# A change to a kernel

A Trainium2 kernel in raw Bass. Each change is traced through the code before it is run; then its result is given, and at the end why.

## The inputs

The reference program's inputs, by name, type and shape:

~~~text
x: float32 [4, 512, 512]
fside_BxSx1_0: float32 [4, 512, 1]
cond_2048: float32 [4, 512]
L1_cond_ada_w: float32 [512, 3072]
L1_cond_ada_b: float32 [3072]
L1_cond_qkv_w: float32 [512, 6144]
L1_cond_qkv_b: float32 [6144]
L1_cond_out_w: float32 [2048, 512]
L1_cond_out_b: float32 [512]
L1_cond_ffn_w1: float32 [512, 2048]
L1_cond_ffn_b1: float32 [2048]
L1_cond_ffn_w2: float32 [2048, 512]
L1_cond_ffn_b2: float32 [512]
~~~

## The kernel

This version passes the check below. Parts that the changes do not touch are left out, as marked.

~~~python
from contextlib import ExitStack
import numpy as np
import concourse.bass as bass
from concourse import mybir
F32 = mybir.dt.float32
F32R = mybir.dt.float32r
I32 = mybir.dt.int32
U16 = mybir.dt.uint16
BF16 = mybir.dt.bfloat16
F16 = mybir.dt.float16
ALU = mybir.AluOpType
ACT = mybir.ActivationFunctionType
AX = mybir.AxisListType
P = 128
B, T, D = 4, 512, 512
H, DH = 16, 128
F = 2048
KTOP = 5120
EPS = 1e-6
SCALE = DH ** -0.5
C = D // P
NT = T // P
KC = F // P
HALF = 1024
QUAD = 4
NHALF = 48
NQKV = 24
NUNIT = 12
STEPS = 32
LEVEL = 16
NCOUNT = T * T // P // 2
EXACT = "counts up to 2048 are exact in float16"
FIRST_TOTAL = 5
HEAD_STEPS = H - 1 - FIRST_TOTAL
TOP_BIT = float(1 << (LEVEL - 1))
COLS = {}
_at = 0
for _name, _n in (("bq", H), ("bk", H), ("bv", H), ("ob", C), ("b1", KC), ("b2", C),
                  ("ada_b", 6 * C), ("s", B * NT), ("cond", C * B)):
    COLS[_name] = (_at, _at + _n)
    _at += _n
NCOLS = _at
def bisection_slots():
    places = [("out", u, r) for u in range(1, 4) for r in range(4)][1:-1]
    places += [("mlp_in", u, r) for u in range(4) for r in range(4) if (u or r == 3) and (u == 0 or r)]
    places += [("mlp_out", u, r) for u in range(4) for r in range(4)]
    del places[LEVEL - HEAD_STEPS]
    return {place: HEAD_STEPS + n for n, place in enumerate(places[:STEPS - HEAD_STEPS])}
SLOTS = bisection_slots()
RANK_SLOT = ("mlp_out", 1, 0)
LN1_SLOT = ("mlp_out", 3, 1)
ADA_STEP = 8
def places():
    place = {}
    for q in range(QUAD):
        for j in range(2):
            place[v_half(q, j)] = (0, j)
    for h in range(H):
        place[qk_half(h)] = (1, h % 2)
    for n in range(NQKV, NHALF):
        place[n] = ((n - NQKV) // 2 % 2, n % 2)
    return place
def v_half(q, j):
    return j if q == 0 else 4 + 6 * (q - 1) + j
def qk_half(h):
    if h < 2:
        return 2 + h
    if h < 14:
        return 4 + 6 * ((h - 2) // 4) + 2 + (h - 2) % 4
    return 22 + h - 14
PLACE = places()
def block_kernel(nc, x, cond, weights, ada_w, cols, out):
    ctx = ExitStack()
    with ctx:
        here = [(nc.sbuf_base + 31) // 32 * 32]
        def at(name, shape, dt, offset):
            return nc.alloc_sbuf_tensor_at(name, shape, dt, offset=offset)
        def room(nbytes):
            offset = here[0]
            here[0] += (nbytes + 31) // 32 * 32
            assert here[0] <= nc.sbuf_usable_end, here[0]
            return offset
        def new(name, shape, dt):
            n = 4 if dt in (F32, F32R, I32) else 2
            for s in shape[1:]:
                n *= s
            return at(name, shape, dt, room(n))
        xm = new("xm", [P, NT, D], F32)
# ... lines 89 to 109 left out
        yT = at("yT", [P, C, T], F32, v_at)
# ... lines 111 to 120 left out
        halves = new("halves", [P, P], F16)
        before = new("before", [P, P], F16)
        ada = new("ada", [P, 6 * C, B], F32)
        ada1 = new("ada1", [P, 2 * C], F32)
        ada2 = new("ada2", [P, 4 * C], F32)
# ... lines 126 to 145 left out
        cnt_s = new("cnt_s", [P, 1], F16)
        n_gt = new("n_gt", [P, 1], F16)
        n_eq = new("n_eq", [P, 1], F16)
        need = new("need", [P, 1], F32)
        rank0 = new("rank0", [P, 1], F32)
        def col(name, i):
            return small[:, COLS[name][0] + i:COLS[name][0] + i + 1]
        bank = [ctx.enter_context(nc.psum_tensor(f"bank{i}", [P, 512], F32)) for i in range(8)]
        def total(step):
            return bank[7 if step < HEAD_STEPS else 3]
        def sem(name):
            return ctx.enter_context(nc.semaphore(name))
        small_in, ada_in, xn_in, tb_in = sem("small_in"), sem("ada_in"), sem("xn_in"), sem("tb_in")
        xr_in = sem("xr_in")
        raw_in = [sem("raw_in0"), sem("raw_in1")]
        ident_zero, consts_ready = sem("ident_zero"), sem("consts_ready")
        w_hi, w_ready = sem("w_hi"), sem("w_ready")
        ada_done = sem("ada_done")
        q_done, k_done, v_done, pv_done = sem("q_done"), sem("k_done"), sem("v_done"), sem("pv_done")
        q_hi, k_hi, v_hi, o_hi = sem("q_hi"), sem("k_hi"), sem("v_hi"), sem("o_hi")
        q_lo, k_lo, v_lo, o_lo = sem("q_lo"), sem("k_lo"), sem("v_lo"), sem("o_lo")
        scores, nbias_ready, exp_done, prob_ready = (sem("scores"), sem("nbias_ready"),
                                                     sem("exp_done"), sem("prob_ready"))
        pt_done, pt_hi, pt_lo = sem("pt_done"), sem("pt_hi"), sem("pt_lo")
        y_done, y_gated, y_back = sem("y_done"), sem("y_gated"), sem("y_back")
# ... lines 171 to 173 left out
        y2_done, y2_gated, y2_back, out_ready = (sem("y2_done"), sem("y2_gated"), sem("y2_back"),
                                                 sem("out_ready"))
        xmax_ready, xexp_done, adj_ready, diag_done = (sem("xmax_ready"), sem("xexp_done"),
                                                       sem("adj_ready"), sem("diag_done"))
        cand_ready, counted_v, counted_s, total_ready = (sem("cand_ready"), sem("counted_v"),
                                                         sem("counted_s"), sem("total_ready"))
# ... lines 180 to 183 left out
        W_CREDIT = 2
        STORE_CREDIT = 16
# ... lines 186 to 189 left out
        def seq(view, b):
            return view[b] if isinstance(b, int) else view[bass.ds(b, 1)].rearrange("a p n -> (a p) n")
        def wait_apart(eng, signal, value):
            eng.wait_ge(signal, value)
            eng.sem_inc(waits_met, 1)
        def w_wait(eng, b, n):
            eng.wait_ge(w_ready, b * NHALF + (n + 1 + W_CREDIT))
        @block.sync
        def _(sp):
            pairs = weights.rearrange("(m s) p n -> m s p n", s=2)
            def load_halves(b, lo, hi):
                with sp.Fori(lo // 2, hi // 2) as m:
                    for slot in range(2):
                        wait_apart(sp, w_ready, b * NHALF + m * 2 + (slot + W_CREDIT - 1))
                        src = pairs[bass.ds(m, 1), slot].rearrange("a p n -> (a p) n")
                        sp.dma_start(wraw[:, slot, :], src).then_inc(raw_in[slot], 16)
            def load_x(b):
                sp.dma_start(rank, seq(x_seq, b)).then_inc(xn_in, 16)
                row = cond[b:b + 1, :] if isinstance(b, int) else cond[bass.ds(b, 1), :]
                sp.dma_start(tb[:, :], row.to_broadcast([P, T])).then_inc(tb_in, 16)
            def load_x_again(b):
                sp.dma_start(xr[:, :, :].rearrange("p i d -> p (i d)"), seq(x_seq, b)).then_inc(xr_in, 16)
            def store(b):
                wait_apart(sp, out_ready, b + 1)
                sp.dma_start(seq(out_seq, b), x2[:, :, :].rearrange("p i d -> p (i d)"))\
                    .then_inc(out_stored, 16)
            def sequence(b, first=False, last=False):
                load_halves(b, 0, 4)
                if not first:
                    store(b - 1)
                load_halves(b, 4, 8)
                if not last:
                    wait_apart(sp, xm_ready, b + 1)
                    load_x(b + 1)
                load_halves(b, 8, NQKV + 6)
                if not last:
                    wait_apart(sp, pt_done, b * (H * NT) + H * NT)
                    load_x_again(b + 1)
                load_halves(b, NQKV + 6, NHALF)
            sp.sem_inc(out_stored, STORE_CREDIT)
            load_x(0)
            load_x_again(0)
            sp.dma_start(small[:, :], cols).then_inc(small_in, 16)
            for c in range(C):
                sp.dma_start(adaw[:, c, :], ada_w[c * P:(c + 1) * P, :]).then_inc(ada_in, 16)
            sequence(0, first=True)
            with sp.Fori(1, B - 1) as b:
                sequence(b)
            sequence(B - 1, last=True)
            store(B - 1)
            sp.wait_ge(out_stored, 16 * B + STORE_CREDIT)
        @block.gpsimd
        def _(pool):
            minus_inf = pool.to_reg(float("-inf"))
            nc.gpsimd.memset(ident[:, :], 0.0).then_inc(ident_zero, 1)
            nc.gpsimd.memset(ones[:, :], 1.0).then_inc(ident_zero, 1)
            nc.gpsimd.memset(halves[:, :], 0.5).then_inc(consts_ready, 1)
            pool.wait_ge(ident_zero, 2)
            nc.gpsimd.affine_select(out=ident[:, :], in_=ident[:, :], compare_op=ALU.not_equal, fill=1.0,
# ... lines 249 to 252 left out
            def clear_diagonal(t):
                wait_apart(pool, adj_ready, t + 1)
                nc.gpsimd.affine_select(out=adj[:, :, :], in_=adj[:, :, :], compare_op=ALU.not_equal,
                                        fill=minus_inf, base=0, pattern=[[-1, NT], [1, T]],
                                        channel_multiplier=-NT).then_inc(diag_done, 1)
            def split_lo(b, n):
                region, half = PLACE[n]
                span = slice(half * HALF, (half + 1) * HALF)
                pool.wait_ge(w_hi, b * NHALF + (n + 1))
                nc.gpsimd.tensor_tensor(w[:, region, 1, span], wraw[:, n % 2, :],
                                        w[:, region, 0, span].bitcast(F32), ALU.subtract)\
                    .then_inc(w_ready, 1)
            def sequence(b, last=False):
                for n in range(NHALF):
                    if n == qk_half(5) and not last:
                        clear_diagonal(b + 1)
                    split_lo(b, n)
# ... lines 270 to 274 left out
        def _(act_e):
            def topk_exp(t):
                act_e.wait_ge(xmax_ready, t + 1)
                for i in range(NT):
                    ins = nc.scalar.activation(adj[:, i, :], adj[:, i, :], ACT.Exp, bias=nxmax[:, i:i + 1],
                                               accum_out=nxsum[:, i:i + 1])
                ins.then_inc(xexp_done, 1)
            def topk_count(t, step):
                src = keys16[:, NCOUNT:, 1] if step < LEVEL else low[:, NCOUNT:]
                act_e.wait_ge(cand_ready, t * STEPS + (step + 1))
                with nc.allow_low_precision(reason=EXACT):
                    nc.scalar.activation(passed_s[:, :], src, ACT.Sign, bias=ncand[:, :],
                                         accum_out=cnt_s[:, :]).then_inc(counted_s, 1)
            def ln_root(k):
                act_e.wait_ge(var_ready, k + 1)
                nc.scalar.activation(std[:, :], var[:, :], ACT.Sqrt).then_inc(std_ready, 1)
            def ln_hi(k, shift, scale1):
                for c in range(C):
                    act_e.wait_ge(zt_done, k * C + (c + 1))
                    nc.scalar.activation(xT[:, 0, c, :], bank[c][:, :], ACT.Identity,
                                         bias=shift[:, c:c + 1], scale=scale1[:, c:c + 1]).then_inc(xt_hi, 1)
            def split_hi(b, n, freed, count):
                region, half = PLACE[n]
                act_e.wait_ge(freed, count)
                act_e.wait_ge(raw_in[n % 2], b * (16 * NHALF // 2) + 16 * (n // 2 + 1))
                nc.scalar.copy(w[:, region, 0, half * HALF:(half + 1) * HALF], wraw[:, n % 2, :])\
                    .then_inc(w_hi, 1)
            def split_v(b, q):
                for j in range(2):
                    if q:
                        split_hi(b, v_half(q, j), v_done, b * H + QUAD * q)
                    else:
                        split_hi(b, v_half(q, j), y2_done, b * C + (Y2_CREDIT - 1))
            def split_qk(b, h):
                if h >= 2:
                    split_hi(b, qk_half(h), k_done, b * H + (h - 1))
                else:
                    split_hi(b, qk_half(h), y2_done, b * C + Y2_CREDIT)
            def split_unit(b, u):
                for half in range(2):
                    n = NQKV + 2 * u + half
                    if u == 0:
                        split_hi(b, n, v_done, b * H + H)
                    elif u == 1:
                        split_hi(b, n, k_done, b * H + H)
                    elif u < 6:
                        split_hi(b, n, y_done, b * C + (u - 1))
                    elif u < 10:
                        split_hi(b, n, f_done, b * KC + 4 * (u - 5))
                    else:
                        split_hi(b, n, y2_done, b * C + (Y2_CREDIT + u - 9))
            def v_part(b, idx):
                act_e.wait_ge(v_done, b * H + (idx + 1))
                if idx == QUAD:
                    act_e.wait_ge(out_stored, b * 16 + STORE_CREDIT)
                bk = bank[4 + idx] if idx < 4 else bank[7]
                nc.scalar.copy(v[:, (idx // 4) % 2, 0, idx % 4, :], bk[:, :]).then_inc(v_hi, 1)
            def qk_part(b, h):
                act_e.wait_ge(q_done, b * H + (h + 1))
                nc.scalar.activation(qk[:, 0, 0, :], bank[4][:, :], ACT.Identity, bias=col("bq", h))\
                    .then_inc(q_hi, 1)
                act_e.wait_ge(k_done, b * H + (h + 1))
                nc.scalar.activation(qk[:, 1, 0, :], bank[5][:, :], ACT.Identity, bias=col("bk", h))\
                    .then_inc(k_hi, 1)
            def head(b, h, last):
                for i in range(NT):
                    act_e.wait_ge(nbias_ready, b * (H * NT) + (h * NT + i + 1))
                    nc.scalar.activation(prob[:, i, :], bank[i][:, :], ACT.Exp, bias=nbias[:, i:i + 1],
                                         scale=SCALE, accum_out=rowsum[:, i:i + 1]).then_inc(exp_done, 1)
                if h + 1 < H:
                    qk_part(b, h + 1)
                if h + 2 < H:
                    split_qk(b, h + 2)
                elif h == 14:
                    split_unit(b, 1)
                for j in range(NT):
                    act_e.wait_ge(pt_done, b * (H * NT) + (h * NT + j + 1))
                    nc.scalar.copy(probT[:, 0, j, :], bank[j][:, :]).then_inc(pt_hi, 1)
                if h + QUAD < H:
                    v_part(b, h + QUAD)
                    if h in (3, 7):
                        split_v(b, h // QUAD + 2)
                if h == 1 and not last:
                    topk_exp(b + 1)
                if FIRST_TOTAL <= h + 1 < H and not last:
                    topk_count(b + 1, h + 1 - FIRST_TOTAL)
                if h == 13:
                    split_unit(b, 0)
                act_e.wait_ge(pv_done, b * H + (h + 1))
                nc.scalar.activation(act[:, 0, h, :], bank[6][:, :], ACT.Identity, bias=col("bv", h))\
                    .then_inc(o_hi, 1)
            def sequence(b, last=False):
                split_qk(b, 0)
                split_qk(b, 1)
                for idx in range(QUAD):
                    v_part(b, idx)
                split_v(b, 1)
                qk_part(b, 0)
                for h in range(H):
                    head(b, h, last)
                def next_count(place):
                    step = SLOTS.get(place)
                    if not last and step is not None and step + 1 < STEPS:
                        topk_count(b + 1, step + 1)
                split_unit(b, 2)
                for u in range(1, 4):
                    for r in range(4):
                        next_count(("out", u, r))
                    split_unit(b, u + 2)
                ln_root(b * 2 + 1)
                ln_hi(b * 2 + 1, ada2[:, C:2 * C], ada2[:, 2 * C:3 * C])
                for f in range(KC):
                    next_count(("mlp_in", f // 4, f % 4))
                    act_e.wait_ge(f_done, b * KC + (f + 1))
                    if f >= 4:
                        act_e.wait_ge(h_lo, b * KC + (f - 3))
                    nc.scalar.activation(tmp[:, f % 4, :], bank[4 + f % 4][:, :], ACT.Gelu,
                                         bias=col("b1", f)).then_inc(g_done, 1)
                    nc.scalar.activation(act[:, 0, f, :], bank[4 + f % 4][:, :], ACT.Gelu,
                                         bias=col("b1", f)).then_inc(h_hi, 1)
                    if f % 4 == 3:
                        split_unit(b, 4 + f // 4 + 2)
                for u in range(4):
                    for r in range(4):
                        next_count(("mlp_out", u, r))
                    if u < 2:
                        split_unit(b, 8 + u + 2)
                        if u == 1 and not last:
                            ln_root(b * 2 + 2)
                    elif u == 2 and not last:
                        split_v(b + 1, 0)
                if not last:
                    ln_hi(b * 2 + 2, ada1[:, 0:C], ada1[:, C:2 * C])
# ... lines 408 to 418 left out
        def _(dve):
            V = nc.vector
            def count(t, step):
                src = keys16[:, :NCOUNT, 1] if step < LEVEL else low[:, :NCOUNT]
                with nc.allow_low_precision(reason=EXACT):
                    V.tensor_scalar(passed_v, src, cand[:, :], None, op0=ALU.is_ge, op1=ALU.add,
                                    accum_out=cnt_v[:, :]).then_inc(counted_v, 1)
            def start_level(t, step):
                V.memset(cand[:, :], TOP_BIT)
                V.memset(bit[:, :], TOP_BIT)
                V.memset(nhbit[:, :], -TOP_BIT / 2)
                V.memset(ncand[:, :], 0.5 - TOP_BIT).then_inc(cand_ready, 1)
                dve.drain()
                count(t, step)
            def topk_rowmax(t):
                dve.wait_ge(xn_in, t * 16 + 16)
                V.tensor_reduce(nxmax[:, :], adj[:, :, :], AX.X, ALU.max, negate=True).then_inc(xmax_ready, 1)
                src = small[:, COLS["s"][0]:COLS["s"][1]].rearrange("p (b i) -> p b i", b=B)
                V.tensor_copy(scur[:, :], src[:, t, :] if isinstance(t, int) else
                              src[:, bass.ds(t, 1), :].rearrange("p a i -> p (a i)"))
# ... lines 439 to 445 left out
            def topk_adj(t):
                dve.drain()
                dve.wait_ge(tb_in, t * 16 + 16)
                for i in range(NT):
                    ins = V.scalar_tensor_tensor(adj[:, i, :], tb[:, :], scur[:, i:i + 1], adj[:, i, :],
                                                 ALU.mult, ALU.mult)
                ins.then_inc(adj_ready, 1)
            def topk_keys(t, lo, hi):
                if lo == 0:
# ... lines 455 to 461 left out
            def topk_step(t, step):
                topk_move(t, step)
                if step % LEVEL != LEVEL - 1:
                    count(t, step + 1)
            def topk_move(t, step):
                dve.wait_ge(total_ready, t * STEPS + (step + 1))
                V.tensor_scalar(step_up[:, :], total(step)[:, 0:1], float(KTOP - P * NCOUNT // 2) - 0.5, bit[:, :],
                                ALU.is_gt, ALU.mult)
                dve.drain()
                V.scalar_tensor_tensor(cand[:, :], step_up[:, :], nhbit[:, :], cand[:, :], ALU.add, ALU.add)
                dve.drain()
                if step % LEVEL != LEVEL - 1:
                    V.tensor_scalar(ncand[:, :], cand[:, :], -1.0, 0.5, ALU.mult, ALU.add).then_inc(cand_ready, 1)
                    V.tensor_scalar(bit[:, :], bit[:, :], 0.5, None, ALU.mult)
                    V.tensor_scalar(nhbit[:, :], nhbit[:, :], 0.5, None, ALU.mult)
                    return
                V.tensor_scalar(found[:, :], cand[:, :], -0.5, None, ALU.add)
                dve.drain()
                if step < LEVEL:
                    V.tensor_scalar(low[:, :], keys16[:, :, 1], found[:, :], float(1 << 17),
                                    ALU.subtract, ALU.mult)
                    dve.drain()
                    V.tensor_tensor(low[:, :], low[:, :], keys16[:, :, 0], ALU.add)
                    dve.drain()
                    start_level(t, step + 1)
                else:
                    with nc.allow_low_precision(reason=EXACT):
                        V.tensor_scalar(eqm[:, :], low[:, :], found[:, :], None, op0=ALU.is_equal, op1=ALU.add,
                                        accum_out=n_eq[:, :])
                        V.tensor_scalar(gtm[:, :], low[:, :], found[:, :], None, op0=ALU.is_gt, op1=ALU.add,
                                        accum_out=n_gt[:, :]).then_inc(ties_counted, 1)
            def topk_mask(t):
# ... lines 494 to 507 left out
                dve.drain()
            def row_stats(src, part, lo, hi):
                for i in range(NT):
                    V.bn_stats(stats[:, i, part, :], src[:, i, lo:hi])
# ... lines 512 to 539 left out
            def v_part(b, idx):
                dve.wait_ge(v_hi, b * H + (idx + 1))
                bk = bank[4 + idx] if idx < 4 else bank[7]
                V.tensor_tensor(v[:, (idx // 4) % 2, 1, idx % 4, :], bk[:, :],
                                v[:, (idx // 4) % 2, 0, idx % 4, :].bitcast(F32), ALU.subtract).then_inc(v_lo, 1)
            def biased_lo(dst, src, bias, hi):
                return V.scalar_tensor_tensor(dst, src, bias, hi.bitcast(F32), ALU.add, ALU.subtract)
            def qk_part(b, h):
                dve.wait_ge(q_hi, b * H + (h + 1))
                biased_lo(qk[:, 0, 1, :], bank[4][:, :], col("bq", h), qk[:, 0, 0, :]).then_inc(q_lo, 1)
                dve.wait_ge(k_hi, b * H + (h + 1))
                biased_lo(qk[:, 1, 1, :], bank[5][:, :], col("bk", h), qk[:, 1, 0, :]).then_inc(k_lo, 1)
            def topk_under_head(t, h):
                if h == 0:
                    topk_rowmax(t)
                elif h == 2:
                    topk_softmax(t)
                    topk_adj(t)
                elif h == 3:
                    topk_keys(t, 0, 2)
                elif h == 4:
                    topk_keys(t, 2, NT)
                    start_level(t, 0)
                elif h < H - 1 and h >= FIRST_TOTAL:
                    count(t, h + 1 - FIRST_TOTAL)
            def head(b, h, last):
                tile = h * NT
                for i in range(NT + 1):
                    if i < NT:
                        dve.wait_ge(scores, b * (H * NT) + (tile + i + 1))
                        V.reduce_max(rowmax[:, i:i + 1], bank[i][:, :], AX.X)
                    if i:
                        dve.wait_ge(exp_done, b * (H * NT) + (tile + i))
                        V.reciprocal(rinv[:, i - 1:i], rowsum[:, i - 1:i])
                    dve.drain()
                    if i < NT:
                        V.tensor_scalar(nbias[:, i:i + 1], rowmax[:, i:i + 1], -SCALE, None, ALU.mult)\
                            .then_inc(nbias_ready, 1)
                    if i:
                        V.tensor_scalar(prob[:, i - 1, :], prob[:, i - 1, :], rinv[:, i - 1:i], None, ALU.mult)\
                            .then_inc(prob_ready, 1)
                if h + 1 < H:
                    qk_part(b, h + 1)
                if FIRST_TOTAL <= h < H - 1 and not last:
                    topk_move(b + 1, h - FIRST_TOTAL)
                for j in range(NT):
                    dve.wait_ge(pt_hi, b * (H * NT) + (tile + j + 1))
                    V.tensor_tensor(probT[:, 1, j, :], bank[j][:, :], probT[:, 0, j, :].bitcast(F32),
                                    ALU.subtract).then_inc(pt_lo, 1)
                if h + QUAD < H:
                    v_part(b, h + QUAD)
                if not last:
                    topk_under_head(b + 1, h)
                dve.wait_ge(o_hi, b * H + (h + 1))
                biased_lo(act[:, 1, h, :], bank[6][:, :], col("bv", h), act[:, 0, h, :]).then_inc(o_lo, 1)
            def gate(done, gated, b, u, bias, gates):
                dve.wait_ge(done, b * C + (u + 1 + (Y2_CREDIT if done is y2_done else 0)))
                V.tensor_scalar(yT[:, u, :], bank[4 + u][:, :], col(bias, u), gates[:, u:u + 1],
                                ALU.add, ALU.mult).then_inc(gated, 1)
            def hidden_lo(b, f):
                dve.wait_ge(h_hi, b * KC + (f + 1))
                V.tensor_tensor(act[:, 1, f, :], tmp[:, f % 4, :], act[:, 0, f, :].bitcast(F32),
                                ALU.subtract).then_inc(h_lo, 1)
            def sequence(b, last=False):
                src = ada[:, 2 * C:6 * C, b] if isinstance(b, int) else \
                    ada[:, 2 * C:6 * C, bass.ds(b, 1)].rearrange("p c a -> p (c a)")
                V.tensor_copy(ada2[:, :], src)
                for idx in range(QUAD):
                    v_part(b, idx)
                qk_part(b, 0)
                for h in range(H):
                    head(b, h, last)
                def step_at(place):
                    if not last and place in SLOTS:
                        topk_step(b + 1, SLOTS[place])
                def attn_gate(u):
                    gate(y_done, y_gated, b, u, "ob", ada2[:, 0:C])
                def mlp_gate(u):
                    gate(y2_done, y2_gated, b, u, "b2", ada2[:, 3 * C:4 * C])
                def add_back(back, base, u):
                    dve.wait_ge(back, b * C + (u + 1))
                    part = slice(u * P, (u + 1) * P)
                    return V.tensor_tensor(x2[:, :, part], base[:, :, part],
                                           bank[u][:, :].rearrange("p (i j) -> p i j", i=NT), ALU.add)
                attn_gate(0)
                for u in range(1, 4):
                    for r in range(4):
                        step_at(("out", u, r))
                        if u > 1 and r == 0:
                            attn_gate(u - 1)
                        if r == 2:
                            add_back(y_back, xm, u - 1)
                attn_gate(3)
                dve.drain()
                row_stats(x2, 0, 0, 3 * P)
                add_back(y_back, xm, 3)
                dve.drain()
                row_stats(x2, 1, 3 * P, D)
                normalise(b * 2 + 1, x2, 2)
                modulate(b * 2 + 1, ada2[:, C:2 * C], ada2[:, 2 * C:3 * C])
                V.tensor_tensor(x2[:, :, :].rearrange("p i d -> p (i d)"),
                                x2[:, :, :].rearrange("p i d -> p (i d)"),
# ... lines 642 to 647 left out
                for u in range(4):
                    for r in range(4):
# ... lines 650 to 654 left out
                        if u == 3 and r == 0:
                            add_back(y2_back, x2, 2).then_inc(y2_added, 1)
                        if not last and ("mlp_out", u, r) == RANK_SLOT:
                            topk_mask(b + 1)
# ... lines 659 to 663 left out
                mlp_gate(3)
                add_back(y2_back, x2, 3).then_inc(out_ready, 1)
            def next_modulation(t):
                src = ada[:, 0:2 * C, t] if isinstance(t, int) else \
                    ada[:, 0:2 * C, bass.ds(t, 1)].rearrange("p c a -> p (c a)")
                V.tensor_copy(ada1[:, :], src)
# ... lines 670 to 690 left out
            modulate(0, ada1[:, 0:C], ada1[:, C:2 * C])
            V.memset(newt[:, :], 0.0).then_inc(o_lo, 1)
            with dve.Fori(0, B - 1) as b:
                sequence(b)
            sequence(B - 1, last=True)
        @block.tensor
        def _(pe):
            def mm3(dst, w_hi_ap, w_lo_ap, x_hi_ap, x_lo_ap, first, last):
                pe.matmul(dst, w_hi_ap, x_hi_ap, start=first, stop=False)
                pe.matmul(dst, w_hi_ap, x_lo_ap, start=False, stop=False)
                return pe.matmul(dst, w_lo_ap, x_hi_ap, start=False, stop=last)
            def take_total(t, step):
                pe.wait_ge(counted_v, t * STEPS + (step + 1))
                pe.wait_ge(counted_s, t * STEPS + (step + 1))
                pe.matmul(total(step)[:, 0:1], ones[:, :], cnt_v[:, :], start=True, stop=False)
                pe.matmul(total(step)[:, 0:1], halves[:, :], cnt_s[:, :], start=False, stop=True)\
                    .then_inc(total_ready, 1)
            def take_ranks(t):
                pe.wait_ge(ties_counted, t + 1)
                pe.matmul(bank[3][:, 0:1], ones[:, :], n_gt[:, :], start=True, stop=True)
                pe.matmul(bank[3][:, 1:2], before[:, :], n_eq[:, :], start=True, stop=True)\
                    .then_inc(ranks_ready, 1)
            def transpose_z(k):
                pe.wait_ge(z_ready, k * NT + NT)
                for c in range(C):
                    for i in range(NT):
                        ins = pe.transpose(bank[c][:, i * P:(i + 1) * P], z[:, i, c * P:(c + 1) * P], ident[:, :])
                    ins.then_inc(zt_done, 1)
            def v_mm(bk, m, c):
                part, rows = slice(c * T, (c + 1) * T), slice(m * P, (m + 1) * P)
                return mm3(bk[:, :], xT[:, 0, c, rows], xT[:, 1, c, rows], w[:, 0, 0, part], w[:, 0, 1, part],
                           c == 0, c == C - 1)
            def first_v_tiles(b):
                for c in range(C):
                    if c % 2 == 0:
                        w_wait(pe, b, v_half(0, c // 2))
                    pe.wait_ge(xt_lo, b * (2 * C) + (c + 1))
                    for m in range(NT):
                        ins = v_mm(bank[4 + m], m, c)
                        if c == C - 1:
                            ins.then_inc(v_done, 1)
            def v_tile(b, idx):
                q, m = idx // 4, idx % 4
                if m == 0:
                    w_wait(pe, b, v_half(q, 1))
                pe.wait_ge(v_lo, b * H + idx)
                for c in range(C):
                    ins = v_mm(bank[7], m, c)
                ins.then_inc(v_done, 1)
            def qk_proj(b, h):
                w_wait(pe, b, qk_half(h))
                for which, bk, done in ((0, bank[4], q_done), (1, bank[5], k_done)):
                    if h == 0:
                        pe.wait_ge(v_lo, b * H + (which + 1))
                    for c in range(C):
                        part = slice((h % 2) * HALF + c * 2 * P + which * P, (h % 2) * HALF + c * 2 * P + which * P + P)
                        ins = mm3(bk[:, :], w[:, 1, 0, part], w[:, 1, 1, part], xT[:, 0, c, :], xT[:, 1, c, :],
                                  c == 0, c == C - 1)
                    ins.then_inc(done, 1)
            def head(b, h, last):
                pe.wait_ge(q_lo, b * H + (h + 1))
                pe.wait_ge(k_lo, b * H + (h + 1))
                for i in range(NT):
                    rows = slice(i * P, (i + 1) * P)
                    mm3(bank[i][:, :], qk[:, 0, 0, rows], qk[:, 0, 1, rows], qk[:, 1, 0, :], qk[:, 1, 1, :],
                        True, True).then_inc(scores, 1)
                step = h - FIRST_TOTAL
                if 0 <= step < HEAD_STEPS and not last:
                    pe.wait_ge(v_lo, b * H + min(h + QUAD, H))
                    take_total(b + 1, step)
                if h + 1 < H:
                    qk_proj(b, h + 1)
                if h == H - 1:
                    wide(b, "out", 0, 0, 12, y_done)
                pe.wait_ge(prob_ready, b * (H * NT) + (h * NT + NT))
                for j in range(NT):
                    for i in range(NT):
                        ins = pe.transpose(bank[j][:, i * P:(i + 1) * P], prob[:, i, j * P:(j + 1) * P], ident[:, :])
                    ins.then_inc(pt_done, 1)
                if h + QUAD < H:
                    if step >= 0 and not last:
                        pe.wait_ge(cand_ready, (b + 1) * STEPS + (step + 2))
                    v_tile(b, h + QUAD)
                if h == H - 1:
                    wide(b, "out", 0, 12, KC - 1, y_done)
                q, m = h // QUAD, h % QUAD
                if m == 0:
                    pe.wait_ge(v_lo, b * H + 4 * (q + 1))
                pe.wait_ge(o_lo, b * H + (h + 1))
                for j in range(NT):
                    pe.wait_ge(pt_lo, b * (H * NT) + (h * NT + j + 1))
                    part = slice(m * P, (m + 1) * P)
                    ins = mm3(bank[6][:, :], v[:, q % 2, 0, j, part], v[:, q % 2, 1, j, part],
                              probT[:, 0, j, :], probT[:, 1, j, :], j == 0, j == NT - 1)
                ins.then_inc(pv_done, 1)
            def transpose_back(b, u, gated, back):
                pe.wait_ge(gated, b * C + (u + 1))
                for i in range(NT):
                    ins = pe.transpose(bank[u][:, i * P:(i + 1) * P], yT[:, u, i * P:(i + 1) * P], ident[:, :])
                ins.then_inc(back, 1)
            def wide(b, phase, u, lo, hi, done):
                unit = (0 if phase == "out" else 8) + u
                for kc in range(lo, hi):
                    if kc % 8 == 0:
                        w_wait(pe, b, NQKV + 2 * unit + kc // 8)
                    if phase == "out" and kc == KC - 1:
                        pe.wait_ge(o_lo, b * H + (H + 1))
                    if phase == "mlp_out" and kc == 0:
                        pe.wait_ge(h_hi, b * KC + (KC - 3 + u))
                    if phase == "mlp_out" and u == 0 and (kc % 4 == 0 or kc == KC - 1):
                        pe.wait_ge(h_lo, b * KC + (KC if kc == KC - 1 else min(kc + 4, KC - 1)))
                    part = slice(kc * P, (kc + 1) * P)
                    ins = mm3(bank[4 + u][:, :], w[:, unit % 2, 0, part], w[:, unit % 2, 1, part],
                              act[:, 0, kc, :], act[:, 1, kc, :], kc == 0, kc == KC - 1)
                    if kc == KC - 1:
                        ins.then_inc(done, 1)
            def between(b, place, last):
                if last:
                    return
                if place in SLOTS:
                    take_total(b + 1, SLOTS[place])
                if place == RANK_SLOT:
                    take_ranks(b + 1)
                if place == LN1_SLOT:
                    pe.wait_ge(y2_added, b + 1)
                    transpose_z(b * 2 + 2)
            def mlp_in(b, last):
                def mm(f, c):
                    unit = 4 + f // 4
                    part = slice(c * T + (f % 4) * P, c * T + (f % 4 + 1) * P)
                    return mm3(bank[4 + f % 4][:, :], w[:, unit % 2, 0, part], w[:, unit % 2, 1, part],
                               xT[:, 0, c, :], xT[:, 1, c, :], c == 0, c == C - 1)
                for c in range(C):
                    if c % 2 == 0:
                        w_wait(pe, b, NQKV + 8 + c // 2)
                    pe.wait_ge(xt_lo, b * (2 * C) + (C + c + 1))
                    for f in range(4):
                        ins = mm(f, c)
                        if c == C - 1:
                            ins.then_inc(f_done, 1)
                    between(b, ("mlp_in", 0, c), last)
                for f in range(4, KC):
                    if f % 4 == 0:
                        w_wait(pe, b, NQKV + 2 * (4 + f // 4) + 1)
                    pe.wait_ge(h_hi, b * KC + (f - 3))
                    for c in range(C):
                        ins = mm(f, c)
                    ins.then_inc(f_done, 1)
                    between(b, ("mlp_in", f // 4, f % 4), last)
            def sequence(b, last=False):
                first_v_tiles(b)
                qk_proj(b, 0)
                for h in range(H):
                    head(b, h, last)
                wide(b, "out", 1, 0, 4, y_done)
                wide(b, "out", 0, KC - 1, KC, y_done)
                for u in range(1, 4):
                    for r in range(4):
                        if u > 1 or r > 0:
                            wide(b, "out", u, 4 * r, 4 * r + 4, y_done)
                        if r == 1:
                            transpose_back(b, u - 1, y_gated, y_back)
                        between(b, ("out", u, r), last)
                transpose_back(b, 3, y_gated, y_back)
                transpose_z(b * 2 + 1)
                mlp_in(b, last)
                for u in range(4):
                    for r in range(4):
                        wide(b, "mlp_out", u, 4 * r, 4 * r + 4, y2_done)
                        if (u, r) in ((1, 1), (2, 3), (3, 0)):
                            transpose_back(b, u - 1, y2_gated, y2_back)
                        between(b, ("mlp_out", u, r), last)
                if not last:
                    pe.wait_ge(xt_lo, b * (2 * C) + 3 * C)
                transpose_back(b, 3, y2_gated, y2_back)
# ... lines 866 to 868 left out
            for step in range(STEPS):
# ... lines 870 to 873 left out
                if step >= ADA_STEP:
                    m = step - ADA_STEP
                    for c in range(C):
                        ins = pe.matmul(bank[0][:, m * B:(m + 1) * B], adaw[:, c, m * P:(m + 1) * P],
                                        small[:, c0 + c * B:c0 + (c + 1) * B], start=c == 0, stop=c == C - 1)
            ins.then_inc(ada_done, 1)
            take_ranks(0)
            transpose_z(0)
# ... lines 882 to 884 left out
def _half_units(qkv_w, out_w, w1, w2):
    n = H * DH
    q = qkv_w.reshape(C, P, 3 * n)
    def pack(a):
        return a.transpose(1, 0, 2).reshape(P, -1)
    halves = np.empty((NHALF, P, HALF), qkv_w.dtype)
    for h in range(H):
        one = np.concatenate([q[:, :, h * DH:(h + 1) * DH], q[:, :, n + h * DH:n + (h + 1) * DH]], axis=2)
        halves[qk_half(h)] = pack(one)
    for g in range(H // QUAD):
        one = pack(q[:, :, 2 * n + g * QUAD * DH:2 * n + (g + 1) * QUAD * DH])
        halves[v_half(g, 0)], halves[v_half(g, 1)] = one[:, :HALF], one[:, HALF:]
    for u in range(4):
        units = (pack(out_w.reshape(KC, P, D)[:, :, u * P:(u + 1) * P]),
                 pack(w1.reshape(C, P, F)[:, :, u * T:(u + 1) * T]),
                 pack(w2.reshape(KC, P, D)[:, :, u * P:(u + 1) * P]))
        for layer, one in enumerate(units):
            at = NQKV + 8 * layer + 2 * u
            halves[at], halves[at + 1] = one[:, :HALF], one[:, HALF:]
    return halves
def kernel(x, fside_BxSx1_0, cond_2048, L1_cond_ada_w, L1_cond_ada_b, L1_cond_qkv_w, L1_cond_qkv_b,
           L1_cond_out_w, L1_cond_out_b, L1_cond_ffn_w1, L1_cond_ffn_b1, L1_cond_ffn_w2, L1_cond_ffn_b2):
    import concourse.bacc as bacc
    from concourse.bass_utils import run_bass_kernel_spmd
    x, s, cond, ada_w, ada_b, qkv_w, qkv_b, out_w, out_b, w1, b1, w2, b2 = (
        np.asarray(a) for a in (x, fside_BxSx1_0, cond_2048, L1_cond_ada_w, L1_cond_ada_b, L1_cond_qkv_w,
                                L1_cond_qkv_b, L1_cond_out_w, L1_cond_out_b, L1_cond_ffn_w1, L1_cond_ffn_b1,
                                L1_cond_ffn_w2, L1_cond_ffn_b2))
    def columns(a):
        return a.reshape(-1, P).T
    cols = np.concatenate([
        columns(qkv_b), columns(out_b), columns(b1), columns(b2), columns(ada_b),
        s.reshape(B, P, NT).transpose(1, 0, 2).reshape(P, B * NT),
        cond.reshape(B, C, P).transpose(2, 1, 0).reshape(P, C * B)], axis=1)
    arrays = {"x_in": np.ascontiguousarray(x), "cond_in": np.ascontiguousarray(cond),
              "weights_in": _half_units(qkv_w, out_w, w1, w2), "ada_w_in": np.ascontiguousarray(ada_w),
              "cols_in": np.ascontiguousarray(cols)}
    nc = bacc.Bacc("TRN2", target_bir_lowering=False, num_devices=1)
    args = [nc.dram_tensor(name, a.shape, mybir.dt.from_np(a.dtype), kind="ExternalInput").ap()
            for name, a in arrays.items()]
    out = nc.dram_tensor("out", (B, T, D), F32, kind="ExternalOutput").ap()
    block_kernel(nc, *args, out)
    return run_bass_kernel_spmd(nc, [arrays], core_ids=[0]).results[0]["out"]
~~~

## The check

Each version is built for the chip and then run in the instruction-level simulator with its race detector on. The run must end, and the outputs must be finite and agree with the reference within bounds. A version can fail by a data race, a semaphore race, a deadlock, NaN or inf, wrong values, a read of memory that it has not written, or a refusal by the build. The simulator fills memory that was never written with NaN and refuses most reads of bytes that still belong to an earlier tile. The race detector takes semaphore waits and drains, with what follows from them, as order. Queue order serves between TensorE's matmuls and transposes, except in the row-tile case below; on another engine it does not order a compute instruction's write after an earlier compute instruction's read, whatever the distance. It also counts as data races, when nothing orders them, two engines on one PSUM bank and 32-partition quadrant, reads included; two matmuls from different row tiles of one tiling mode into one bank and quadrant; and two Pool instructions in which different Q7 cores both read or both write the same 16 partitions, the cores being counted from each operand's start partition. A wait on an engine's compute instruction covers its earlier compute instructions. Most reads of SBUF or PSUM bytes last written under another tensor's name are refused, padding included.

## Change 1, to the kernel above

~~~diff
--- before.py
+++ after.py
@@ -32,6 +32,7 @@
 EXACT = "counts up to 2048 are exact in float16"
 FIRST_TOTAL = 5
 HEAD_STEPS = H - 1 - FIRST_TOTAL
+BANKS = {"out": (7, 4, 5, 6), "mlp_out": (4, 5, 6, 7)}
 TOP_BIT = float(1 << (LEVEL - 1))
 COLS = {}
 _at = 0
@@ -41,13 +42,13 @@
     _at += _n
 NCOLS = _at
 def bisection_slots():
-    places = [("out", u, r) for u in range(1, 4) for r in range(4)][1:-1]
+    places = [("out", u, r) for u in range(1, 4) for r in range(4)][3:-1]
     places += [("mlp_in", u, r) for u in range(4) for r in range(4) if (u or r == 3) and (u == 0 or r)]
     places += [("mlp_out", u, r) for u in range(4) for r in range(4)]
     del places[LEVEL - HEAD_STEPS]
     return {place: HEAD_STEPS + n for n, place in enumerate(places[:STEPS - HEAD_STEPS])}
 SLOTS = bisection_slots()
-RANK_SLOT = ("mlp_out", 1, 0)
+RANK_SLOT = ("mlp_out", 1, 1)
 LN1_SLOT = ("mlp_out", 3, 1)
 ADA_STEP = 8
 def places():
@@ -57,8 +58,9 @@
             place[v_half(q, j)] = (0, j)
     for h in range(H):
         place[qk_half(h)] = (1, h % 2)
-    for n in range(NQKV, NHALF):
-        place[n] = ((n - NQKV) // 2 % 2, n % 2)
+    for unit in range(NUNIT):
+        for j in range(2):
+            place[unit_half(unit, j)] = (unit % 2, j)
     return place
 def v_half(q, j):
     return j if q == 0 else 4 + 6 * (q - 1) + j
@@ -67,7 +69,9 @@
         return 2 + h
     if h < 14:
         return 4 + 6 * ((h - 2) // 4) + 2 + (h - 2) % 4
-    return 22 + h - 14
+    return 24 + h - 14
+def unit_half(unit, j):
+    return 22 + j if unit == 0 else NQKV + 2 * unit + j
 PLACE = places()
 def block_kernel(nc, x, cond, weights, ada_w, cols, out):
     ctx = ExitStack()
@@ -152,7 +156,7 @@
             return small[:, COLS[name][0] + i:COLS[name][0] + i + 1]
         bank = [ctx.enter_context(nc.psum_tensor(f"bank{i}", [P, 512], F32)) for i in range(8)]
         def total(step):
-            return bank[7 if step < HEAD_STEPS else 3]
+            return bank[6 if step < HEAD_STEPS else 3]
         def sem(name):
             return ctx.enter_context(nc.semaphore(name))
         small_in, ada_in, xn_in, tb_in = sem("small_in"), sem("ada_in"), sem("xn_in"), sem("tb_in")
@@ -228,10 +232,10 @@
                 load_halves(b, NQKV + 6, NHALF)
             sp.sem_inc(out_stored, STORE_CREDIT)
             load_x(0)
-            load_x_again(0)
             sp.dma_start(small[:, :], cols).then_inc(small_in, 16)
             for c in range(C):
                 sp.dma_start(adaw[:, c, :], ada_w[c * P:(c + 1) * P, :]).then_inc(ada_in, 16)
+            load_x_again(0)
             sequence(0, first=True)
             with sp.Fori(1, B - 1) as b:
                 sequence(b)
@@ -312,7 +316,7 @@
                     split_hi(b, qk_half(h), y2_done, b * C + Y2_CREDIT)
             def split_unit(b, u):
                 for half in range(2):
-                    n = NQKV + 2 * u + half
+                    n = unit_half(u, half)
                     if u == 0:
                         split_hi(b, n, v_done, b * H + H)
                     elif u == 1:
@@ -358,7 +362,7 @@
                     topk_exp(b + 1)
                 if FIRST_TOTAL <= h + 1 < H and not last:
                     topk_count(b + 1, h + 1 - FIRST_TOTAL)
-                if h == 13:
+                if h == 11:
                     split_unit(b, 0)
                 act_e.wait_ge(pv_done, b * H + (h + 1))
                 nc.scalar.activation(act[:, 0, h, :], bank[6][:, :], ACT.Identity, bias=col("bv", h))\
@@ -377,7 +381,9 @@
                     if not last and step is not None and step + 1 < STEPS:
                         topk_count(b + 1, step + 1)
                 split_unit(b, 2)
-                for u in range(1, 4):
+                next_count(("out", 1, 3))
+                split_unit(b, 3)
+                for u in (2, 3):
                     for r in range(4):
                         next_count(("out", u, r))
                     split_unit(b, u + 2)
@@ -578,10 +584,10 @@
                     if i:
                         V.tensor_scalar(prob[:, i - 1, :], prob[:, i - 1, :], rinv[:, i - 1:i], None, ALU.mult)\
                             .then_inc(prob_ready, 1)
+                if FIRST_TOTAL <= h < H - 1 and not last:
+                    topk_move(b + 1, h - FIRST_TOTAL)
                 if h + 1 < H:
                     qk_part(b, h + 1)
-                if FIRST_TOTAL <= h < H - 1 and not last:
-                    topk_move(b + 1, h - FIRST_TOTAL)
                 for j in range(NT):
                     dve.wait_ge(pt_hi, b * (H * NT) + (tile + j + 1))
                     V.tensor_tensor(probT[:, 1, j, :], bank[j][:, :], probT[:, 0, j, :].bitcast(F32),
@@ -592,9 +598,9 @@
                     topk_under_head(b + 1, h)
                 dve.wait_ge(o_hi, b * H + (h + 1))
                 biased_lo(act[:, 1, h, :], bank[6][:, :], col("bv", h), act[:, 0, h, :]).then_inc(o_lo, 1)
-            def gate(done, gated, b, u, bias, gates):
+            def gate(done, gated, b, u, bias, gates, banks):
                 dve.wait_ge(done, b * C + (u + 1 + (Y2_CREDIT if done is y2_done else 0)))
-                V.tensor_scalar(yT[:, u, :], bank[4 + u][:, :], col(bias, u), gates[:, u:u + 1],
+                V.tensor_scalar(yT[:, u, :], bank[banks[u]][:, :], col(bias, u), gates[:, u:u + 1],
                                 ALU.add, ALU.mult).then_inc(gated, 1)
             def hidden_lo(b, f):
                 dve.wait_ge(h_hi, b * KC + (f + 1))
@@ -613,20 +619,24 @@
                     if not last and place in SLOTS:
                         topk_step(b + 1, SLOTS[place])
                 def attn_gate(u):
-                    gate(y_done, y_gated, b, u, "ob", ada2[:, 0:C])
+                    gate(y_done, y_gated, b, u, "ob", ada2[:, 0:C], BANKS["out"])
                 def mlp_gate(u):
-                    gate(y2_done, y2_gated, b, u, "b2", ada2[:, 3 * C:4 * C])
+                    gate(y2_done, y2_gated, b, u, "b2", ada2[:, 3 * C:4 * C], BANKS["mlp_out"])
                 def add_back(back, base, u):
                     dve.wait_ge(back, b * C + (u + 1))
                     part = slice(u * P, (u + 1) * P)
                     return V.tensor_tensor(x2[:, :, part], base[:, :, part],
                                            bank[u][:, :].rearrange("p (i j) -> p i j", i=NT), ALU.add)
                 attn_gate(0)
-                for u in range(1, 4):
+                step_at(("out", 1, 3))
+                attn_gate(1)
+                for u in (2, 3):
                     for r in range(4):
                         step_at(("out", u, r))
-                        if u > 1 and r == 0:
-                            attn_gate(u - 1)
+                        if u == 3 and r == 0:
+                            attn_gate(2)
+                        if u == 2 and r == 1:
+                            add_back(y_back, xm, 0)
                         if r == 2:
                             add_back(y_back, xm, u - 1)
                 attn_gate(3)
@@ -756,27 +766,30 @@
                         True, True).then_inc(scores, 1)
                 step = h - FIRST_TOTAL
                 if 0 <= step < HEAD_STEPS and not last:
-                    pe.wait_ge(v_lo, b * H + min(h + QUAD, H))
+                    pe.wait_ge(o_lo, b * H + (h + 1))
                     take_total(b + 1, step)
                 if h + 1 < H:
                     qk_proj(b, h + 1)
                 if h == H - 1:
-                    wide(b, "out", 0, 0, 12, y_done)
+                    wide(b, "out", 0, 12, KC - 1, y_done)
+                    wide(b, "out", 1, 0, 8, y_done)
                 pe.wait_ge(prob_ready, b * (H * NT) + (h * NT + NT))
                 for j in range(NT):
                     for i in range(NT):
                         ins = pe.transpose(bank[j][:, i * P:(i + 1) * P], prob[:, i, j * P:(j + 1) * P], ident[:, :])
                     ins.then_inc(pt_done, 1)
                 if h + QUAD < H:
-                    if step >= 0 and not last:
-                        pe.wait_ge(cand_ready, (b + 1) * STEPS + (step + 2))
                     v_tile(b, h + QUAD)
-                if h == H - 1:
-                    wide(b, "out", 0, 12, KC - 1, y_done)
+                elif h < H - 1:
+                    wide(b, "out", 0, 4 * (h + QUAD - H), 4 * (h + QUAD - H) + 4, y_done)
+                else:
+                    wide(b, "out", 1, 8, 12, y_done)
                 q, m = h // QUAD, h % QUAD
                 if m == 0:
                     pe.wait_ge(v_lo, b * H + 4 * (q + 1))
                 pe.wait_ge(o_lo, b * H + (h + 1))
+                if 0 <= step < HEAD_STEPS and not last:
+                    pe.wait_ge(cand_ready, (b + 1) * STEPS + (step + 2))
                 for j in range(NT):
                     pe.wait_ge(pt_lo, b * (H * NT) + (h * NT + j + 1))
                     part = slice(m * P, (m + 1) * P)
@@ -792,15 +805,15 @@
                 unit = (0 if phase == "out" else 8) + u
                 for kc in range(lo, hi):
                     if kc % 8 == 0:
-                        w_wait(pe, b, NQKV + 2 * unit + kc // 8)
-                    if phase == "out" and kc == KC - 1:
-                        pe.wait_ge(o_lo, b * H + (H + 1))
+                        w_wait(pe, b, unit_half(unit, kc // 8))
+                    if phase == "out" and kc >= KC - 2:
+                        pe.wait_ge(o_lo, b * H + (kc + 2))
                     if phase == "mlp_out" and kc == 0:
                         pe.wait_ge(h_hi, b * KC + (KC - 3 + u))
                     if phase == "mlp_out" and u == 0 and (kc % 4 == 0 or kc == KC - 1):
                         pe.wait_ge(h_lo, b * KC + (KC if kc == KC - 1 else min(kc + 4, KC - 1)))
                     part = slice(kc * P, (kc + 1) * P)
-                    ins = mm3(bank[4 + u][:, :], w[:, unit % 2, 0, part], w[:, unit % 2, 1, part],
+                    ins = mm3(bank[BANKS[phase][u]][:, :], w[:, unit % 2, 0, part], w[:, unit % 2, 1, part],
                               act[:, 0, kc, :], act[:, 1, kc, :], kc == 0, kc == KC - 1)
                     if kc == KC - 1:
                         ins.then_inc(done, 1)
@@ -822,7 +835,7 @@
                                xT[:, 0, c, :], xT[:, 1, c, :], c == 0, c == C - 1)
                 for c in range(C):
                     if c % 2 == 0:
-                        w_wait(pe, b, NQKV + 8 + c // 2)
+                        w_wait(pe, b, unit_half(4, c // 2))
                     pe.wait_ge(xt_lo, b * (2 * C) + (C + c + 1))
                     for f in range(4):
                         ins = mm(f, c)
@@ -831,7 +844,7 @@
                     between(b, ("mlp_in", 0, c), last)
                 for f in range(4, KC):
                     if f % 4 == 0:
-                        w_wait(pe, b, NQKV + 2 * (4 + f // 4) + 1)
+                        w_wait(pe, b, unit_half(4 + f // 4, 1))
                     pe.wait_ge(h_hi, b * KC + (f - 3))
                     for c in range(C):
                         ins = mm(f, c)
@@ -842,12 +855,15 @@
                 qk_proj(b, 0)
                 for h in range(H):
                     head(b, h, last)
-                wide(b, "out", 1, 0, 4, y_done)
+                wide(b, "out", 1, 12, KC - 1, y_done)
                 wide(b, "out", 0, KC - 1, KC, y_done)
-                for u in range(1, 4):
+                wide(b, "out", 1, KC - 1, KC, y_done)
+                between(b, ("out", 1, 3), last)
+                for u in (2, 3):
                     for r in range(4):
-                        if u > 1 or r > 0:
-                            wide(b, "out", u, 4 * r, 4 * r + 4, y_done)
+                        wide(b, "out", u, 4 * r, 4 * r + 4, y_done)
+                        if u == 2 and r == 0:
+                            transpose_back(b, 0, y_gated, y_back)
                         if r == 1:
                             transpose_back(b, u - 1, y_gated, y_back)
                         between(b, ("out", u, r), last)
@@ -899,8 +915,8 @@
                  pack(w1.reshape(C, P, F)[:, :, u * T:(u + 1) * T]),
                  pack(w2.reshape(KC, P, D)[:, :, u * P:(u + 1) * P]))
         for layer, one in enumerate(units):
-            at = NQKV + 8 * layer + 2 * u
-            halves[at], halves[at + 1] = one[:, :HALF], one[:, HALF:]
+            for j in range(2):
+                halves[unit_half(4 * layer + u, j)] = one[:, j * HALF:(j + 1) * HALF]
     return halves
 def kernel(x, fside_BxSx1_0, cond_2048, L1_cond_ada_w, L1_cond_ada_b, L1_cond_qkv_w, L1_cond_qkv_b,
            L1_cond_out_w, L1_cond_out_b, L1_cond_ffn_w1, L1_cond_ffn_b1, L1_cond_ffn_w2, L1_cond_ffn_b2):
~~~

### Trace

1. Hunks in diff order.
- `BANKS`: "out" units use banks 7, 4, 5, 6; "mlp_out" keeps 4 to 7.
- `bisection_slots` slice `[3:-1]`; `RANK_SLOT` moves to ("mlp_out", 1, 1).
- `places`, `qk_half`, `unit_half`: unit 0 takes halves 22 and 23, heads 14 and 15 take 24 and 25.
- `total(step)`: bank 6 instead of 7 for steps 0 to 9.
- SP: `load_x_again(0)` after the `adaw` loads.
- ACT: `split_unit(b, 0)` at head 11; `next_count` starts at ("out", 1, 3).
- DVE: `topk_move` before `qk_part`; gates take banks; attention gates and `add_back` move.
- PE: `take_total` waits `o_lo`; `wide` for unit 0 in heads 12 to 15 and unit 1 from head 15; the `cand_ready` wait moves from `v_tile` to before the PV matmuls; `o_lo` wait for `kc >= KC - 2`; `transpose_back(b, 0)` moves.
- Packing uses `unit_half`.

2. Is the half order still what ACT, Pool and SP assume? ACT splits 0/1, 2, 3, then 4, 5; heads 0 to 3 give 6, 7, 8, 9, and head 3 adds 10, 11. Heads 4 to 7 give 12 to 15, then 16, 17. Heads 8 to 11 give 18 to 21, and head 11 adds 22, 23. Head 12 gives 24, head 13 gives 25, head 14 gives 26, 27. This is the load order and Pool's order. Packing and `PLACE` use the same functions: 22, 23 in region 0; 24, 25 and 26, 27 in region 1.

3. Is region 0 free at head 11? `split_unit(b, 0)` waits `v_done` 16 of the batch. `v_tile(15)`, the last reader of V weights, raises it in PE head 11. The ACT call follows `v_part(b, 15)`, which waits for the same value, so there is no cycle. Unit 1 still waits `k_done` 16, raised by `qk_proj(15)` in PE head 14, before PE needs the probabilities.

4. Totals in bank 6. At head 5, step 0, PE waits `o_lo >= b*16 + 6`. The memset of `newt` gave one, so this is five `biased_lo`, heads 0 to 4. Bank 6 of head 4 was read by ACT (through `o_hi`) and then DVE, so both reads are over. PE writes column 0 and raises `total_ready`; `topk_move` reads it. The PV matmuls write bank 6 only after `pe.wait_ge(cand_ready, (b + 1) * STEPS + (step + 2))`. `start_level` makes the count 1 and move 0 makes it 2; that increment follows the read of the total and two drains. At head 14, step 9 waits for 11, which move 9 gives, since 9 is not 15. Head 15 has step 10 and neither take nor wait; the bound `step < HEAD_STEPS` matches.

5. Does that make a cycle? Step `h-5` is counted by ACT and DVE in their head `h-1`, before the `o_hi` and `o_lo` of that head, and those need only PV of head `h-1`. PE then takes the total and issues `qk_proj(h+1)`. DVE waits `total_ready` before `q_hi`, in the same order as PE produces them. No cycle.

6. Bank 7 for unit 0 at head 12. Its last content is `v_tile(15)`, read by ACT and then by DVE in head 11. The `v_lo` 16 wait at `m == 0` stands after `wide`, so does anything earlier order the DVE read? In the non-last form `o_lo` 13 covers DVE's head 11, in which `v_part` precedes `biased_lo`. In the last form `take_total` is absent, but `prob_ready` for `12*4 + 4` is waited before the transposes and comes from DVE's head 12, behind that read. The detector counts a wait on an engine's compute instruction as covering earlier compute instructions of the engine. The accumulation stays open to the end of head 15; `v_tile` has finished and totals are in banks 6 and 3, so no start in bank 7 clears its bits. The Trainium skill's PSUM page warns that a second `first_mm` in a bank and quadrant would do so silently.

7. `act` slices. Heads 12, 13, 14 read kc 0–3, 4–7, 8–11. Before head 12's `wide`, even the last batch has `o_lo` 12 from PV of head 11, which is heads 0 to 10, and later heads go further. Head 15 reads 12, 13, 14: PV of head 14 waited `o_lo` 15, heads 0 to 13, and kc 14 waits 16. kc 15 waits 17. All are ordered.

8. Unit 1 in bank 4 at head 15: `qk_proj(15)` wrote it, and the ACT and DVE reads end in `q_lo` 16, waited at the start of the head. Unit 2's bank 5 is covered by `k_lo` 16. Unit 3's bank 6 is covered by `o_lo` 17 at kc 15. Weight waits fall on kc 0 and 8, and each is passed: unit 0 at heads 12 and 14, unit 1 both in head 15. `y_done` rises 1, 2 in unit order, so splits of units 2 and 3 overwrite regions 0 and 1 only after their last reads.

9. Slots by hand. The out places are (1,3), (2,0–3), (3,0–2): eight, with index 6, (3,1), deleted. Steps: (1,3)=10, (2,0–3)=11–14, (3,0)=15, (3,2)=16; ten `mlp_in` places 17–26; `mlp_out` (0,0–3)=27–30, (1,0)=31. That makes 22. ACT's `next_count` covers 11 to 31; step 10 is counted at head 14 on both engines. Ranks at (1,1) follow step 31, with `ties_counted` ordering the bank 3 write after the DVE read.

10. The out phase by hand. PE: y_done 1, 2, total 10, `wide` 2 r0, transpose 0 (y_gated 1), total 11, r1, transpose 1 (y_gated 2). DVE: gate 0, step 10, gate 1, step 11, step 12, `add_back` 0, step 13, `add_back` 1. Each PE wait is met by a DVE instruction already behind. For u=3, gate 2 follows step 15 at r0, and PE asks for y_gated 3 at r1 after supplying that total. `add_back` 2 comes at r2, after transpose 2. ACT's `split_unit(3)` waits y_done 2, available before total 10. No cycle.

11. Bank 3 then: total 16 at (3,2) is read by DVE before `attn_gate(3)`; `transpose_back(b, 3)` waits y_gated 4. The first total in bank 3 follows the `pt_lo` waits of head 15. In `mlp_in` the c=3 `xt_lo` wait precedes the (0,3) total; `modulate` is left out.

12. DVE neighbours of the moved `topk_move`: drains in the head loop separate it from the earlier `count`, and its own drains order `step_up` and `cand`. `ncand` is rewritten only after `total_ready`, which follows `counted_s`.

13. In `mlp_out`, PE (1,1) runs `transpose_back(b, 0)` before `take_ranks`, so `mlp_gate(0)` must precede `topk_mask` on DVE. Its call is in left-out lines, which stand ahead of the mask call in the same loop. Aliases of `low`, `xr` and the prologue's other bank uses are also unseen. Moving `load_x_again(0)` changes only issue order; `xr_in` still counts 16.

14. No fault follows from the printed lines. The riskiest new access is unit 0's write of bank 7 in head 12 of the last batch, closed by `pe.wait_ge(prob_ready, ...)`; next is PV over the total in bank 6, closed by the `cand_ready` wait. The forecast is a pass, with residual doubt in the unseen aliases and gate placement.

Verdict before the run: it passes the check (chance of passing: 86 in 100).

### Result

The version passed the check.

## Why change 1 passed

A near version failed with a data race:

~~~text
RaceCondition: Single-core race (core 0)
WRITE(act_55) without proper synchronization with prior op READ(act_55) which is PE instruction #1429, but this WRITE is only synchronized with PE instructions through #1410.
Prior Instruction I-7241 :  PE Matmult out=[dt.float32@bank7_set:[[512, 128], [1, 512]]] in=[dt.float32r@act_55_set+7168:[[16384, 128], [1, 512]], dt.float32r@w_53_set+1792:[[8192, 128], [1, 128]]] start_tensor_calc=False stop_tensor_calc=False tile_size=(128, 128) tile_position=(0, 0) 
[cut]
~~~

From that version to this one:

~~~diff
--- before.py
+++ after.py
@@ -807,6 +807,6 @@
                     if kc % 8 == 0:
                         w_wait(pe, b, unit_half(unit, kc // 8))
-                    if phase == "out" and kc == KC - 1:
-                        pe.wait_ge(o_lo, b * H + (H + 1))
+                    if phase == "out" and kc >= KC - 2:
+                        pe.wait_ge(o_lo, b * H + (kc + 2))
                     if phase == "mlp_out" and kc == 0:
                         pe.wait_ge(h_hi, b * KC + (KC - 3 + u))
~~~

The place most easily broken is unit 0's block 14. `wide(b, "out", 0, 12, KC - 1, y_done)` now runs in head 15 ahead of the `prob_ready` wait. Before it, PE head 15 waits only `q_lo` and `k_lo` 16, which DVE raises in its head 14 ahead of that head's `biased_lo`. `take_total` and its `o_lo` wait are absent, since step 10 is not below `HEAD_STEPS`. PV of head 14 waited `o_lo` 15: the `newt` memset plus heads 0 to 13.

`pe.wait_ge(o_lo, b * H + (kc + 2))` asks 16 at `kc` 14, so head 14 too is written, and asks the same 17 as before at `kc` 15.

The near version waited only at `KC - 1`. Its message shows PE reading `act` at offset 7168 = 14 * 512 and `w` at 1792 = 14 * 128 into bank 7, which is unit 0, block 14, high part. The unordered write is not printed; it is likely ACT's head 14 `nc.scalar.activation(act[:, 0, h, :], ...)`, gated only by `pv_done`.

In the earlier kernel this read followed `prob_ready` 15 * 4 + 4, raised by DVE after head 14's `o_lo`.

The deciding rule is the check's: only waits and drains, with what follows from them, order two engines. The code supplies the counts.

On a chip. No chip run of this version is shown, and a pass in the simulator leaves that open.

The trace in hindsight. Step 7 decided it: it asked which heads each block needs and closed `kc` 14 with 16, the line the near version lacks. Step 14 ranks bank 7 in head 12 as the riskiest access and does not name block 14 there, although step 7 had closed it. Steps 11 and 13 rest partly on left-out lines: `modulate` for the `xt_lo` order, and the position of `mlp_gate(0)` ahead of the mask, which is a guess. The pass settles in the simulator the doubts step 14 leaves about aliases and gate placement.

To carry over. When a matmul block is moved ahead of a wait, list which producers that wait covered indirectly, and for each slice it reads count whether the remaining semaphore values reach that slice's write, including iterations where a conditional wait is absent.
